# Column-attention score vectors cut into four uneven parts, with the opening of the projection pass rescheduled on ScalarE, VectorE and TensorE

A Trainium2 kernel in raw Bass, reviewed for correctness before it was run.

## The reference

~~~python
import numpy as np
import jax
import jax.numpy as jnp
def _softmax(x, axis=-1):
    return jax.nn.softmax(x, axis=axis)
def _gelu(x):
    return jax.nn.gelu(x, approximate=True)
def _silu(x):
    return jax.nn.silu(x)
def _sigmoid(x):
    return jax.nn.sigmoid(x)
def _layernorm(x, axis=-1, eps=1e-05):
    m = jnp.mean(x, axis=axis, keepdims=True)
    v = jnp.var(x, axis=axis, keepdims=True)
    return (x - m) / jnp.sqrt(v + eps)
def _scatter_add(tgt, idx, src, axis=0):
    return tgt.at[idx].add(src)
def _segment_sum(src, seg, n):
    return jax.ops.segment_sum(src, seg, n)
kernel_name = 'mk_conv_preact_d1_conv_nhwc384_r2_e948ff'
def setup_inputs(seed: int=0):
    np.random.seed(seed)
    _w = jnp.asarray
    def _rec_inputs():
        import jax
        import jax.numpy as jnp
        _gk = jax.random.key(seed)
        x = -9.26e-05 + 0.9999 * jax.random.normal(jax.random.fold_in(_gk, 1), (1, 128, 192, 192), jnp.float32)
        return x
    x = _rec_inputs()
    def _L0_conv_setup():
        import jax, jax.numpy as jnp
        import numpy as np
        N_HEAD = 12
        SCALING = 0.17677669529663687
        key = jax.random.key(seed)
        ks = jax.random.split(key, 6)
        B, R, C, E = (1, 128, 192, 192)
        s = 1.0 / np.sqrt(E)
        return {'x': jax.random.normal(ks[0], (B, R, C, E), dtype=jnp.float32), 'Wq': jax.random.normal(ks[1], (E, E), dtype=jnp.float32) * s, 'Wk': jax.random.normal(ks[2], (E, E), dtype=jnp.float32) * s, 'Wv': jax.random.normal(ks[3], (E, E), dtype=jnp.float32) * s, 'Wq_s': jax.random.normal(ks[4], (E, E), dtype=jnp.float32) * s, 'Wk_s': jax.random.normal(ks[5], (E, E), dtype=jnp.float32) * s, 'res_mask': jnp.ones((B, C), dtype=jnp.int32), 'seq_mask': jnp.ones((B, R), dtype=jnp.int32)}
    _L0_conv_all = _L0_conv_setup()
    _L0_conv_in = {k: v for k, v in _L0_conv_all.items() if k in ('Wq', 'Wk', 'Wv', 'Wq_s', 'Wk_s', 'res_mask', 'seq_mask')}
    del _L0_conv_all
    return {'x': x, 'L0_conv_Wq': _L0_conv_in['Wq'], 'L0_conv_Wk': _L0_conv_in['Wk'], 'L0_conv_Wv': _L0_conv_in['Wv'], 'L0_conv_Wq_s': _L0_conv_in['Wq_s'], 'L0_conv_Wk_s': _L0_conv_in['Wk_s'], 'L0_conv_res_mask': _L0_conv_in['res_mask'], 'L0_conv_seq_mask': _L0_conv_in['seq_mask']}
def reference(x, L0_conv_Wq, L0_conv_Wk, L0_conv_Wv, L0_conv_Wq_s, L0_conv_Wk_s, L0_conv_res_mask, L0_conv_seq_mask):
    import jax
    import jax.numpy as jnp
    def _L0_conv_ref(x, Wq, Wk, Wv, Wq_s, Wk_s, res_mask, seq_mask):
        import jax, jax.numpy as jnp
        import numpy as np
        N_HEAD = 12
        SCALING = 0.17677669529663687
        B, R, C, E = x.shape
        H = N_HEAD
        D = E // H
        NEG = jnp.finfo(x.dtype).min
        scale_s = 1.0 / np.sqrt(D)
        msa = jnp.transpose(x, (0, 2, 1, 3))
        q0 = msa[:, :, 0]
        Qs = (q0 @ Wq_s).reshape(B, C, 1, H, D)
        Qs = jnp.transpose(Qs, (0, 1, 3, 2, 4)) * scale_s
        Ks = (msa @ Wk_s).reshape(B, C, R, H, D)
        Ks = jnp.transpose(Ks, (0, 1, 3, 4, 2))
        QKs = Qs @ Ks
        QKs = jnp.where(seq_mask[:, None, None, None, :] == 0, NEG, QKs)
        sw = jax.nn.softmax(QKs, axis=-1)
        sw = jnp.transpose(sw, (0, 4, 1, 2, 3))
        scaling = SCALING / np.sqrt(C)
        Q = (x @ Wq).reshape(B, R, C, H, D) * scaling * sw
        K = (x @ Wk).reshape(B, R, C, H, D)
        V = (x @ Wv).reshape(B, R, C, H, D)
        QK = jnp.einsum('brihd,brjhd->bhij', Q, K)
        rm = res_mask[:, :, None] * res_mask[:, None, :]
        QK = jnp.where(rm[:, None, :, :] == 0, NEG, QK)
        attn = jax.nn.softmax(QK, axis=-1)
        out = jnp.einsum('bhij,brjhd->brihd', attn, V)
        return out.reshape(B, R, C, E)
    def _gn(v, G=32, eps=1e-05):
        B_, H_, W_, C_ = v.shape
        g = v.reshape(B_, H_, W_, G, C_ // G)
        m = jnp.mean(g, axis=(1, 2, 4), keepdims=True)
        s = jnp.var(g, axis=(1, 2, 4), keepdims=True)
        return ((g - m) / jnp.sqrt(s + eps)).reshape(v.shape)
    def _ln_c(v, eps=1e-06):
        m = jnp.mean(v, axis=-1, keepdims=True)
        s = jnp.var(v, axis=-1, keepdims=True)
        return (v - m) / jnp.sqrt(s + eps)
    def _ln_t(v, eps=1e-05):
        m = jnp.mean(v, axis=-1, keepdims=True)
        s = jnp.var(v, axis=-1, keepdims=True)
        return (v - m) / jnp.sqrt(s + eps)
    def _to_tokens(v):
        B_, H_, W_, C_ = v.shape
        return v.reshape(B_, H_ * W_, C_)
    def _from_tokens(t, like):
        return t.reshape(like.shape)
    x = x + _L0_conv_ref(_gn(x), L0_conv_Wq, L0_conv_Wk, L0_conv_Wv, L0_conv_Wq_s, L0_conv_Wk_s, L0_conv_res_mask, L0_conv_seq_mask)
    return x
_drawn_inputs = setup_inputs
def setup_inputs(seed=0):
    import zlib
    import numpy as np
    out = dict(_drawn_inputs(seed))
    spreads = {}
    factors = {'L0_conv_Wq': 8.0, 'L0_conv_Wk': 8.0, 'L0_conv_Wq_s': 8.0, 'L0_conv_Wk_s': 8.0}
    for name, (base, spread) in spreads.items():
        noise = np.random.default_rng([zlib.crc32(name.encode()), seed]).standard_normal(out[name].shape)
        drawn = base * np.exp(spread * noise) if base else spread * noise
        out[name] = jnp.asarray(drawn.astype(out[name].dtype))
    for name, factor in factors.items():
        out[name] = (out[name] * factor).astype(out[name].dtype)
    return out
~~~

## The kernel before

This version passed the check below.

Parts that the change does not touch are left out, as marked.

~~~python
import concourse.bass as bass
from concourse import mybir
from contextlib import ExitStack
fp32 = mybir.dt.float32
fp16 = mybir.dt.float16
int32 = mybir.dt.int32
ALU = mybir.AluOpType
ACT = mybir.ActivationFunctionType
AX = mybir.AxisListType
R, C, E, H = 128, 192, 192, 12
D = E // H
G, GC = 32, E // 32
P = 128
E1 = E - P
HALF = H // 2
EH = HALF * D
FMAX = 3.4028234663852886e38
EPS = 1e-5
U_SCALE = 0.125
SW_SCALE = 2.0
CI = 8
NQ = CI // 2
NCH = C // CI
CHUNK = CI * E
NSLOT = 6
CW = (2 * EH + E, 2 * EH)
RI = 16
NRC = R // RI
NV = HALF
CB = 16
NB_HI = C // CB
UG = 3
UJ = C // 2 // UG
WQ, WK, WV, WQS, WKS = range(5)
def row_column_attention(nc, x, wq, wk, wv, wqs, wks, res_mask, seq_mask, out):
    xs = x.rearrange("b r c e -> (b r) c e")
    outs = out.rearrange("b r c e -> (b r) c e")
    xt_dram = nc.dram_tensor("xt_scratch", [NCH, P, 3 * NQ * 2 * R], fp16, kind="Internal").ap()
    v0_dram = nc.dram_tensor("v0_scratch", [2, P, R, 2 * EH], fp16, kind="Internal").ap()
    v1_dram = nc.dram_tensor("v1_scratch", [2, 2, E1, R, EH], fp16, kind="Internal").ap()
    ctx = ExitStack()
    with ctx:
        def sb(name, shape, dt=fp32):
            return ctx.enter_context(nc.sbuf_tensor(name, shape, dt))
        def sem(name):
            return ctx.enter_context(nc.semaphore(name))
        BIG = sb("BIG", [P, C * E])
        HEADW = 2 * C * D
        AREA = HEADW // 4
        QK = BIG[:, :].bitcast(fp16).rearrange("p (k w n) -> p k w n", k=HALF, w=2)
        QA = QK[:, :, 0, :].rearrange("p k (n d) -> p k n d", d=D)
        KA = QK[:, :, 1, :].rearrange("p k (b d c) -> p k b d c", d=D, c=CB)
        RAW = BIG[:, :].rearrange("p (a n) -> p a n", n=AREA)
        def raw(c, t=None):
            a = (c % 2) * 3 * NQ
            lo, n = (a, 3 * NQ) if t is None else (a + t * NQ, NQ)
            return RAW[:, lo:lo + n, (c // 2) * P:(c // 2 + 1) * P]
        HW = HEADW // 2
        V0 = [BIG[:, k * HEADW:k * HEADW + RI * EH].bitcast(fp16).rearrange("p (r s e) -> p r s e", s=2, e=EH)
# ... lines 60 to 62 left out
        XO = [BIG[:, k * HEADW + HW:(k + 1) * HEADW] for k in range(HALF)]
        EXTRA = sb("EXTRA", [P, 15104])
        place = [0]
        def part(n):
            place[0] += n
            return EXTRA[:, place[0] - n:place[0]]
        U0 = part(C * H).bitcast(fp16).rearrange("p (a j s h) -> p a j s h", a=2, s=2, h=H)
        U1w = part(C * H)
# ... lines 71 to 73 left out
        SCL = part(C // 2)
        SCO = part(C // 2)
        EXPO = part(P)
        ring = place[0]
        TT = [part(CHUNK).bitcast(fp16) for _ in range(4)]
        at_vs = place[0]
        VS = [part(CHUNK).bitcast(fp16).rearrange("p (i h s e) -> p i h s e", h=2, s=2, e=EH) for _ in range(2)]
        row_i = part(C).bitcast(int32)
        XR = [EXTRA[:, ring + k * CHUNK:ring + (k + 1) * CHUNK] for k in range(NSLOT)]
        place[0] = 0
        WS = part(4 * E).rearrange("p (w t n) -> p w t n", w=2, t=2)
        QX = part(2 * E).rearrange("p (t n) -> p t n", t=2)
        GM = part(9 * P).rearrange("p (a b n) -> p a b n", a=3, b=3)
        place[0] = at_tq
        ST = part(3 * NCH * 6).rearrange("p (t c s) -> p t c s", t=3, c=NCH)
        DM = part(3 * 2 * NCH).rearrange("p (t k) -> p t k", t=3)
        DM2 = part(3 * 2 * NCH).rearrange("p (t k) -> p t k", t=3)
        MT = EXTRA[:, ring - 256:ring]
        M01 = EXTRA[:, 0:2 * C].rearrange("p (t n) -> p t n", t=2)
        NEG = EXTRA[:, 2 * C:4 * C].rearrange("p (t n) -> p t n", t=2)
        place[0] = 4 * C
        at_at = place[0]
        AT = part(HALF * 2 * C).bitcast(fp16).rearrange("p (h t n) -> p h t n", h=HALF, t=2)
        TQ1 = [EXTRA[:, at_at + k * 4 * EH:at_at + (k + 1) * 4 * EH] for k in range(4)]
        at_lg = place[0]
        LG = [part(2 * 256).rearrange("p (t n) -> p t n", t=2) for _ in range(2)]
        LLOW = [part(2 * C).rearrange("p (t n) -> p t n", t=2) for _ in range(2)]
        OLOW = [EXTRA[:, at_lg + k * 512:at_lg + (k + 1) * 512] for k in range(3)]
        XT = TT
        XO = XO + [EXTRA[:, at_vs:at_vs + HW], EXTRA[:, ring + 2 * CHUNK:ring + 2 * CHUNK + HW]]
        XO = [q.rearrange("p (t r e) -> p t r e", t=2, e=EH) for q in XO]
        SW = sb("SW", [P, C * H])
        W = SW[:, 0:9 * E].rearrange("p (w t n) -> p w t n", w=3, t=3)
        X0 = SW[:, 9 * E:11 * E].rearrange("p (t n) -> p t n", t=2)
        ones = SW[:, 11 * E:11 * E + P]
        QROW = SW[:, 6 * E:8 * E].rearrange("p (t n) -> p t n", t=2)
        QM0 = SW[:, 8 * E:8 * E + 2 * UJ * 8].rearrange("p (i h) -> p i h", h=8)
        QM1 = SW[:, 8 * E + 2 * UJ * 8:8 * E + 2 * UJ * H].rearrange("p (i h) -> p i h", h=4)
        WKT = sb("WKT", [P, 2 * 256])[:, :].rearrange("p (t n) -> p t n", t=2)
        WP = sb("WP", [P, 3, 2, sum(CW)], fp16)
# ... lines 114 to 132 left out
        PS = ctx.enter_context(nc.psum_tensor("PS", [P, 8, 512], fp32))
        GS = PS[:, 6, 2 * C:2 * C + 6].rearrange("p (b a) -> p b a", a=2)
        SCP = PS[:, 6, 0:NQ * 4 * H].rearrange("p (q s a h) -> p q s a h", q=NQ, s=2, a=2)
        STP = PS[0:CI * H, 7, 0:P]
        SWP = PS[:, 7, P:P + CI * H]
# ... lines 138 to 140 left out
        N_WEIGHTS = 3 * 4 + 2 * 2
        N_PARAMS = 2 + 1
# ... lines 143 to 197 left out
        s_kvl = [sem(f"kv_lows{h}") for h in range(2)]
        s_tq = [sem(f"weighted_q{h}") for h in range(2)]
        s_qh = [sem(f"q_highs{h}") for h in range(2)]
        s_ql = [sem(f"q_lows{h}") for h in range(2)]
# ... lines 202 to 217 left out
        s_out = [sem(f"out_stored{k}") for k in range(NRC)]
        def when(eng, s, value):
            if not isinstance(value, int) or value > 0:
                eng.wait_ge(s, value)
        NG0 = C // 2
        NG1 = C // 4
        TURNS = NCH // 4
        def v_stored(c):
            return sum(32 if b < P // CI else 64 for b in range(c % 2, c + 1, 2))
        TAKERS = []
        for c in range(NCH):
            if c % 2 == 0 and c // 2 < UG:
                TAKERS += [("u", c // 2, m) for m in range(2)]
            TAKERS += [("p", NQ * c + g) for g in range(NQ)]
        def pair_of_banks(taker):
            b = 2 * (TAKERS.index(taker) % 3)
            return PS[:, b:b + 2, :]
        def projected0(s):
            return pair_of_banks(("p", s))
        def score_vector(k, m, a):
            return pair_of_banks(("u", k, m))[:, a, 0:UJ * H].rearrange("p (j h) -> p j h", h=H)
        def wait_for_banks(eng, taker):
            r = TAKERS.index(taker)
            if r < 3:
                return
            last = TAKERS[r - 3]
            if last[0] == "u":
                eng.wait_ge(s_ul, 2 * last[1] + last[2] + 1)
            else:
                eng.wait_ge(s_kvl[0], last[1] + 1)
                if last[1] < NQ:
                    eng.wait_ge(s_tq[0], last[1] + 1)
        def wait_for_lows(eng, c):
# ... lines 251 to 253 left out
        def highs(c, t):
            return t + 1 if c == 0 else 3 + c
        def projected1(g):
            b = 2 * ((g + 3) % 4)
            return PS[:, b:b + 2, :].rearrange("p a (b n) -> p b a n", b=2)
        def k_pair(c, g, low):
            c0 = (c % 2) * CI + 2 * g
            return KA[:, :, c // 2 + low * NB_HI, :, c0:c0 + 2]
        def k_four(t, g, low):
            c0 = 4 * g % CB
            b = t * 2 + 4 * g // CB + low * NB_HI
            return KA[:, :, bass.ds(b, 1), :, c0:c0 + 4].rearrange("p k a d c -> p k (a d) c")
        def tq0(s):
            return TQ0[s % 4].rearrange("p (i k d) -> p i k d", i=2, d=D)
        def tq1(g):
            return TQ1[g % 4].rearrange("p (i k d) -> p i k d", i=4, d=D)
        W_PARTS = ((0, WQ, 0, EH), (EH, WK, 0, EH), (2 * EH, WV, 0, E),
                   (CW[0], WQ, EH, EH), (CW[0] + EH, WK, EH, EH))
        def score_groups(c):
            return ((c + 1) * NQ - 1) // UJ + 1
        EARLY_AV = 7
        def attended_bank(m):
            return (m + 6) % 8
        HP = HALF // 2
        BLOCK = [(0, 0), (0, 1), (1, 0), (1, 1), (0, 2), (1, 2)]
        BLOCK += [(n, hp) for n in range(2, NRC) for hp in range(HP)]
        NB = len(BLOCK)
        opens = [min(j for j in range(NB) if BLOCK[j][0] == n) for n in range(NRC)]
        closes = [max(j for j in range(NB) if BLOCK[j][0] == n) for n in range(NRC)]
        V_AT = [n % NV for n in range(NRC)]
        X_AT = list(range(NRC))
        def fill(at, h, n):
            return h * at.count(at[n]) + at[:n + 1].count(at[n])
        block = ctx.enter_context(nc.Block())
        @block.sync
        def _(sp):
# ... lines 290 to 307 left out
            def store_v(c):
                sp.wait_ge(s_kvl[0], NQ * (c + 1))
                for h in range(2):
                    if c < P // CI:
# ... lines 312 to 314 left out
                    else:
                        j0 = c * CI - P
                        for k in range(2):
                            sp.dma_start(v1_dram[h, k, j0:j0 + CI, :, :].rearrange("i r s -> r i s"),
                                         VS[c % 2][:, :, h, k, :]).then_inc(s_vs[c % 2], 16)
            for c in range(3):
# ... lines 321 to 436 left out
        def _(act):
# ... lines 438 to 477 left out
            nc.scalar.activation(spare, ident[:, 0:1], ACT.Exp)
            def normalise_x(c, tiles=range(3)):
                for t in tiles:
                    nc.scalar.activation(raw(c, t), raw(c, t), ACT.Identity, bias=abc[:, 3 + t:4 + t],
                                         scale=abc[:, t:t + 1]).then_inc(s_n, 1)
            def xn_high(c):
                when(act, s_pj[0], NQ * (c - 3))
                when(act, s_sp[c % 4], 16 * (c // 4))
                if 1 <= c < 5:
# ... lines 487 to 491 left out
                               ).then_inc(s_h, 1)
            def first_xn_high():
                to = TT[0].rearrange("p (t s q n) -> p s t q n", t=3, s=2, n=P)[:, 0, :, :, :]
                act.wait_ge(s_ab, 1)
                for t in range(3):
                    normalise_x(0, (t,))
                    act.wait_ge(s_n, t + 1)
                    nc.scalar.copy(to[:, t, :, :], raw(0, t)).then_inc(s_h, 1)
            def u_high(k):
                js = slice(k * UJ, (k + 1) * UJ)
                act.wait_ge(s_u, 2 * k + 1)
                when(act, s_const, 3)
                for a in range(2):
                    ins = nc.scalar.copy(U0[:, a, js, 0, :], score_vector(k, 0, a))
                ins.then_inc(s_uh, 1)
                act.wait_ge(s_u, 2 * k + 2)
                for a, rows in enumerate((slice(0, E1), slice(E1, P))):
                    ins = nc.scalar.copy(U1[rows, js, 0, a, :], score_vector(k, 1, a)[rows])
                ins.then_inc(s_uh, 1)
            def scores_low(c):
                act.wait_ge(s_sc, c + 1)
                when(act, s_se, c)
                nc.scalar.activation(SCL.rearrange("p (q n) -> p q n", q=NQ),
                                     SCP[:, :, 1, :, :].rearrange("p q a h -> p q (a h)"), ACT.Identity,
                                     bias=seqneg, scale=seqscale).then_inc(s_sl, 1)
# ... lines 517 to 524 left out
            def row_weights(c):
# ... lines 526 to 528 left out
                nc.scalar.mul(SW[:, c * CI * H:(c + 1) * CI * H], SWP, SW_SCALE).then_inc(s_sw, 1)
            def v_high0(c, g):
                s = NQ * c + g
                act.wait_ge(s_pj[0], s + 1)
                if g == 0 and c >= 2:
                    act.wait_ge(s_vs[c % 2], v_stored(c - 2))
                nc.scalar.copy(VS[c % 2][:, 2 * g:2 * g + 2, :, 0, :],
                               projected0(s)[:, :, 2 * EH:2 * EH + E].rearrange("p i (h e) -> p i h e", h=2)
                               ).then_inc(s_vh, 1)
            def q_high0(c, g):
                s = NQ * c + g
                act.wait_ge(s_tq[0], s + 1)
                nc.scalar.copy(QA[:, :, 2 * s:2 * s + 2, :], tq0(s).rearrange("p i k d -> p k i d")
                               ).then_inc(s_qh[0], 1)
            first_xn_high()
            u_high(0)
            xn_high(1)
            scores_low(0)
            exponent(0)
            normalise_weights(0)
            v_high0(0, 0)
            row_weights(0)
            v_high0(0, 1)
            q_high0(0, 0)
            xn_high(2)
            v_high0(0, 2)
            scores_low(1)
            q_high0(0, 1)
            v_high0(0, 3)
            exponent(1)
            normalise_weights(1)
            xn_high(3)
            q_high0(0, 2)
            row_weights(1)
            for c in range(1, NCH):
                if c + 3 < NCH:
                    xn_high(c + 3)
                v_high0(c, 0)
                q_high0(c - 1, NQ - 1)
                if c == 1:
                    scores_low(2)
                if c + 1 < NCH:
                    exponent(c + 1)
                if c + 4 < NCH:
                    normalise_x(c + 4, (0,))
                v_high0(c, 1)
                if c + 1 < NCH:
                    normalise_weights(c + 1)
                q_high0(c, 0)
                if c + 2 < NCH:
                    scores_low(c + 2)
                if c + 4 < NCH:
                    normalise_x(c + 4, (1,))
                v_high0(c, 2)
                q_high0(c, 1)
                if c + 1 < NCH:
                    row_weights(c + 1)
                if c + 4 < NCH:
                    normalise_x(c + 4, (2,))
                v_high0(c, 3)
                if c % 2 and (c + 1) // 2 < UG:
                    u_high((c + 1) // 2)
                q_high0(c, 2)
            q_high0(NCH - 1, NQ - 1)
            for h in range(2):
                def q_high1(n, g):
                    act.wait_ge(s_tq[1], n + 1)
                    nc.scalar.copy(QA[:, :, bass.ds(4 * n, 4), :], tq1(g).rearrange("p i k d -> p k i d")
                                   ).then_inc(s_qh[1], 1)
                def body(t):
                    for g in range(8):
# ... lines 600 to 629 left out
                def store_out(h, n):
                    k, rows, cols = X_AT[n], slice(n * RI, (n + 1) * RI), slice(h * EH, (h + 1) * EH)
                    act.wait_ge(s_ad[h], 2 * closes[n] + 1)
                    act.dma_start(outs[rows, 0:P, cols].rearrange("r i e -> i r e"), XO[k][:, 0, :, :]
                                 ).then_inc(s_out[k], 16)
                    act.wait_ge(s_lo[h], closes[n] + 1)
                    act.dma_start(outs[rows, P:C, cols].rearrange("r i e -> i r e"), XO[k][0:E1, 1, :, :]
                                 ).then_inc(s_out[k], 16)
                for j in range(NB):
# ... lines 639 to 642 left out
                    if j - 2 in closes:
                        store_out(h, closes.index(j - 2))
                store_out(h, NRC - 1)
        @block.vector
        def _(dve):
# ... lines 648 to 653 left out
            def statistics(c):
                dve.wait_ge(s_raw, c + 1)
                for t in range(3):
                    ins = v.bn_stats(ST[:, t, c, :], raw(c, t))
                return ins
            sv = ST.rearrange("p t c (a s) -> p t (c a) s", s=3)
            K = 2 * NCH
            n_sub = NQ * P // 2
            members = C * GC * R // n_sub
            first = CI * GC * R // n_sub
# ... lines 664 to 686 left out
            step(ins)
            step(v.tensor_tensor(DM, sv[:, :, :, 1], shift.unsqueeze(2).to_broadcast([P, 3, K]), ALU.subtract))
            v.tensor_reduce(s12[:, :, 0], DM, AX.X, ALU.add)
            step(v.tensor_tensor(DM2, DM, DM, ALU.mult))
            v.tensor_reduce(s3, sv[:, :, :, 2], AX.X, ALU.add)
            step(v.tensor_reduce(s2, DM2, AX.X, ALU.add))
            v.scalar_tensor_tensor(s12[:, :, 1], s2, float(n_sub), s3, ALU.mult, ALU.add).then_inc(s_st, 1)
            v.tensor_reduce(head8, ident[:, :].rearrange("p (h s) -> p h s", s=D), AX.X, ALU.add)
            dve.wait_ge(s_params, 16 * N_PARAMS)
            step(v.tensor_scalar(seq01, seq_i[:, :], 0, None, ALU.not_equal))
# ... lines 697 to 714 left out
            dve.wait_ge(s_x0t, 1)
            v.tensor_scalar(QX[:, 0, :], PS[:, 6, 0:C], abc[:, 0:1], abc[:, 3:4], ALU.mult, ALU.add)
            v.tensor_scalar(QX[0:E1, 1, :], PS[0:E1, 6, C:2 * C], abc[0:E1, 1:2], abc[0:E1, 4:5],
                            ALU.mult, ALU.add).then_inc(s_x0n, 1)
            def normalise_x(c):
                for t in range(3):
                    v.tensor_scalar(raw(c, t), raw(c, t), abc[:, t:t + 1], abc[:, 3 + t:4 + t],
                                    ALU.mult, ALU.add).then_inc(s_nd, 1)
            def queries_by_head(k):
                cols = slice(2 * k * UJ, 2 * (k + 1) * UJ)
                if k == 0:
                    dve.wait_ge(s_qs, 1)
                    dve.wait_ge(s_wl, len(W_PARTS))
                    q0, q1 = PS[:, 7, 0:C], PS[0:E1, 7, C:2 * C]
                else:
                    dve.wait_ge(s_qm, 2)
                    dve.wait_ge(s_u, 2 * k)
                    q0, q1 = QROW[:, 0, :], QROW[0:E1, 1, :]
                v.tensor_tensor(QM0, q0[:, cols].unsqueeze(2).to_broadcast([P, 2 * UJ, 8]),
                                head8.unsqueeze(1).to_broadcast([P, 2 * UJ, 8]), ALU.mult)
                v.tensor_tensor(QM1[0:E1], q1[:, cols].unsqueeze(2).to_broadcast([E1, 2 * UJ, 4]),
                                head8[0:E1, 0:4].unsqueeze(1).to_broadcast([E1, 2 * UJ, 4]),
                                ALU.mult).then_inc(s_qm, 1)
            def keep_queries():
                v.tensor_copy(QROW[:, 0, :], PS[:, 7, 0:C])
                v.tensor_copy(QROW[0:E1, 1, :], PS[0:E1, 7, C:2 * C]).then_inc(s_qm, 1)
            def first_low(c):
                tt = TT[c].rearrange("p (t s n) -> p t s n", t=3, s=2)
                dve.wait_ge(s_h, highs(c, 2))
                v.tensor_tensor(tt[:, 2, 1, :].rearrange("p (q n) -> p q n", n=P), raw(c, 2),
                                tt[:, 2, 0, :].rearrange("p (q n) -> p q n", n=P), ALU.subtract).then_inc(s_lf, 1)
            def u_low(k):
                js = slice(k * UJ, (k + 1) * UJ)
                dve.wait_ge(s_uh, 2 * k + 1)
                for a in range(2):
                    ins = v.tensor_tensor(U0[:, a, js, 1, :], score_vector(k, 0, a), U0[:, a, js, 0, :], ALU.subtract)
                ins.then_inc(s_ul, 1)
                dve.wait_ge(s_uh, 2 * k + 2)
                for a, rows in enumerate((slice(0, E1), slice(E1, P))):
                    ins = v.tensor_tensor(U1[rows, js, 1, a, :], score_vector(k, 1, a)[rows], U1[rows, js, 0, a, :],
                                          ALU.subtract)
                ins.then_inc(s_ul, 1)
            def score(c):
                dve.wait_ge(s_sl, c + 1)
                when(dve, s_stt, c)
                v.scalar_tensor_tensor(SCO.rearrange("p (q n) -> p q n", q=NQ),
                                       SCP[:, :, 0, :, :].rearrange("p q a h -> p q (a h)"), seqscale,
                                       SCL.rearrange("p (q n) -> p q n", q=NQ), ALU.mult, ALU.add).then_inc(s_se, 1)
            def score_max(c):
                dve.wait_ge(s_stt, c + 1)
                when(dve, s_sex, c)
                v.tensor_reduce(smx[0:CI * H, :], STP, AX.X, ALU.max, negate=True).then_inc(s_smx, 1)
            def invert_sums(c):
                dve.wait_ge(s_sex, c + 1)
                v.reciprocal(sinv[0:CI * H, :], ssum[0:CI * H, :]).then_inc(s_rs, 1)
            def k_high0(c, g):
                s = NQ * c + g
                dve.wait_ge(s_vh, s + 1)
                if s == 0:
                    wait_for_lows(dve, 1)
                v.tensor_copy(k_pair(c, g, 0), projected0(s)[:, :, EH:2 * EH].rearrange("p i (k d) -> p k d i", d=D)
                              ).then_inc(s_kh, 1)
            def weighted_q(c, g):
                s = NQ * c + g
                dve.wait_ge(s_vh, s + 1)
                when(dve, s_ql[0], s - 3)
# ... lines 781 to 783 left out
                v.tensor_tensor(tq0(s), projected0(s)[:, :, 0:EH].rearrange("p i (k d) -> p i k d", d=D),
                                swv.unsqueeze(3).to_broadcast([P, 2, HALF, D]), ALU.mult).then_inc(s_tq[0], 1)
            def kv_low0(c, g):
                s = NQ * c + g
                ps = projected0(s)
                vs = VS[c % 2][:, 2 * g:2 * g + 2, :, :, :]
                v.tensor_tensor(vs[:, :, :, 1, :],
                                ps[:, :, 2 * EH:2 * EH + E].rearrange("p i (h e) -> p i h e", h=2),
                                vs[:, :, :, 0, :], ALU.subtract)
                dve.wait_ge(s_kh, s + 1)
                v.tensor_tensor(k_pair(c, g, 1), ps[:, :, EH:2 * EH].rearrange("p i (k d) -> p k d i", d=D),
                                k_pair(c, g, 0), ALU.subtract).then_inc(s_kvl[0], 1)
            normalise_x(1)
            queries_by_head(0)
            first_low(0)
            keep_queries()
            u_low(0)
            normalise_x(2)
            first_low(1)
            score(0)
            score_max(0)
            invert_sums(0)
            for g in range(NQ):
                k_high0(0, g)
                kv_low0(0, g)
                weighted_q(0, g)
                if g == 1:
                    score(1)
                    first_low(2)
            score_max(1)
            normalise_x(3)
            invert_sums(1)
            normalise_x(4)
            for c in range(1, NCH):
                if c + 1 < NCH and c > 1:
                    score_max(c + 1)
                vectors = c % 2 and (c + 1) // 2 < UG
                for g in range(NQ):
                    k_high0(c, g)
                    weighted_q(c, g)
                    kv_low0(c, g)
                    if c == 1 and g == 0:
                        score(2)
                        score_max(2)
                    if g == 0 and c + 1 < NCH:
                        invert_sums(c + 1)
                    if g == 0 and vectors:
                        queries_by_head((c + 1) // 2)
                    if g == 1 and c + 2 < NCH:
                        score(c + 2)
                if vectors:
                    u_low((c + 1) // 2)
            dve.wait_ge(s_sc, NCH)
            dve.wait_ge(s_params, 16 * N_PARAMS)
            dve.wait_ge(s_res, 16 * 3)
            v.tensor_scalar(res01, res_i[:, :], 0, None, ALU.not_equal)
            step(v.tensor_scalar(row01, row_i, 0, None, ALU.not_equal))
            step(v.tensor_scalar(M01[:, 0, :], row01, res01[:, 0:1], None, ALU.mult))
            step(v.tensor_scalar(M01[:, 1, :], row01, res01[:, 1:2], None, ALU.mult))
            v.tensor_scalar(NEG[:, :, :], M01[:, :, :], -1.0, FMAX, ALU.add, ALU.mult)
            for h in range(2):
                def body(t):
                    for g in range(8):
# ... lines 847 to 851 left out
                        for b in range(2):
                            ins = v.tensor_tensor(tq1(g)[:, 2 * b:2 * b + 2, :, :],
                                                  ps[:, b, :, 0:EH].rearrange("p a (k d) -> p a k d", d=D),
                                                  swv[:, 2 * b:2 * b + 2, :].unsqueeze(3)
                                                  .to_broadcast([P, 2, HALF, D]), ALU.mult)
                        ins.then_inc(s_tq[1], 1)
                        kl, kh = (k_four(t, g, low).rearrange("p k d (b a) -> p k d b a", a=2) for low in (1, 0))
# ... lines 859 to 874 left out
                for k in range(HALF):
# ... lines 876 to 887 left out
                    step(v.tensor_reduce(lmx, lv, AX.X, ALU.max))
                    v.tensor_tensor(lv, lv, lmx.unsqueeze(2).to_broadcast([P, 2, C]),
                                    ALU.subtract).then_inc(s_ls[h], 1)
                    dve.wait_ge(s_le[h], k + 1)
                    step(v.tensor_reduce(lsum, lv, AX.X, ALU.add))
                    step(v.reciprocal(linv, lsum))
                    step(v.tensor_tensor(lg[:, :, C:256], lg[:, :, P:C],
                                         linv.unsqueeze(2).to_broadcast([P, 2, E1]), ALU.mult))
                    v.tensor_tensor(lv, lv, linv.unsqueeze(2).to_broadcast([P, 2, C]),
                                    ALU.mult).then_inc(s_at[h], 1)
                    if k:
                        attention_low(k - 1)
                attention_low(HALF - 1)
                for m in range(2 * NB):
                    (n, hp), t = BLOCK[m // 2], m % 2
                    if t == 0 and opens[n] == m // 2:
                        dve.wait_ge(s_xl[X_AT[n]], 32 * fill(X_AT, h, n))
                    rows = E1 if t else P
# ... lines 906 to 910 left out
        def _(pe):
            mm = nc.tensor.matmul
            tile_at = (slice(0, P), slice(P, 256), slice(E1, E))
            def group_members(t):
                pe.wait_ge(s_mt, 3)
# ... lines 916 to 920 left out
            def add_groups(s, n):
                for b in range(3):
                    for t in range(3):
                        ins = mm(GS[:, b, 0:n], GM[:, t, b, :], s[:, t:t + 1] if n == 1 else s[:, t, :],
                                 start=t == 0, stop=t == 2)
                return ins
            two = ident[:, :].bitcast(fp16)
            def keep_awake(n):
                for _ in range(n):
                    mm(PS[:, 0, 0:256], two[:, 0:P], two, start=True, stop=True)
            def x_transposes(c):
                pe.wait_ge(s_x[c % NSLOT], 16 * (c // NSLOT + 1))
                when(pe, s_raw, c - 1)
                for q in range(NQ):
                    for t in range(3):
                        at = q * 2 * E + t * P
# ... lines 937 to 939 left out
            pe.wait_ge(s_const, 2)
            keep_awake(12)
            for c in range(NCH):
                x_transposes(c)
# ... lines 944 to 966 left out
            nc.tensor.transpose(PS[:, 7, P:E], wk1[:, 0:P], ident[0:E1, 0:E1])
            nc.tensor.transpose(PS[:, 7, E:256], wk0[0:E1, 0:P], ident[0:E1, 0:E1])
            nc.tensor.transpose(PS[0:E1, 7, 256:384], wk0[:, P:E], ident[:, :])
            nc.tensor.transpose(PS[0:E1, 7, 384:448], wk1[:, P:E], ident[0:E1, 0:E1])
            nc.tensor.transpose(PS[0:E1, 7, 448:512], wk0[0:E1, P:E], ident[0:E1, 0:E1]).then_inc(s_wkt, 1)
            pe.wait_ge(s_raw, NCH)
            keep_awake(20)
            pe.wait_ge(s_st, 1)
            add_groups(s12, 2).then_inc(s_mm, 1)
            keep_awake(20)
            pe.wait_ge(s_x0n, 1)
            pe.wait_ge(s_wkr, 1)
            for m, (lo, n) in enumerate(((0, P), (P, E1))):
                po = PS[0:n, 7, m * C:(m + 1) * C]
                mm(po, WS[:, 0, 0, lo:lo + n], QX[:, 0, :], start=True, stop=False)
                ins = mm(po, WS[0:E1, 0, 1, lo:lo + n], QX[0:E1, 1, :], start=False, stop=True)
            ins.then_inc(s_qs, 1)
            def score_vectors(k):
                pe.wait_ge(s_qm, k + 2 if k else 1)
                pe.wait_ge(s_raw, NCH)
                for m in range(2):
                    wait_for_banks(pe, ("u", k, m))
                    for a in range(2):
                        po = score_vector(k, m, a)
                        e0 = P if m else a * E1
                        cols = slice(a, 2 * UJ, 2)
                        mm(po[:, :, 0:8], WKT[:, 0, e0:e0 + P], QM0[:, cols, :], start=True, stop=True)
                        ins = mm(po[:, :, 8:H], WKT[0:E1, 1, e0:e0 + P], QM1[0:E1, cols, :], start=True, stop=True)
                    ins.then_inc(s_u, 1)
            def scores(c):
                wait_for_lows(pe, c)
                pe.wait_ge(s_ul, 2 * score_groups(c))
                when(pe, s_se, c)
                tt = TT[c % 4].rearrange("p (t s n) -> p t s n", t=3, s=2)
                for q in range(NQ):
                    j, n = NQ * c + q, slice(q * P, (q + 1) * P)
                    for a, t in ((0, 0), (1, 2)):
                        mm(SCP[:, q, :, a, :], tt[:, t, 0, n], U0[:, a, j, :, :], start=q == 0 and a == 0,
                           stop=False, skip_group_check=True)
                        mm(SCP[:, q, 0, a, :], tt[:, t, 1, n], U0[:, a, j, 0, :], start=False, stop=False,
# ... lines 1007 to 1023 left out
            def full_rows(outs, xt, q, wc, first, last):
                for a, t in ((0, 0), (1, 2)):
                    for j, (s, w) in enumerate(((0, 0), (0, 1), (1, 0))):
                        ins = mm(outs[a], xt[:, t, s, q * P:(q + 1) * P], WP[:, t, w, wc], start=first and j == 0,
                                 stop=last and j == 2, skip_group_check=True)
                return ins
            def half_rows(outs, xt, q, wc, first, last):
                for j, (s, w) in enumerate(((0, 0), (0, 1), (1, 0))):
                    for a, rows in ((0, slice(0, E1)), (1, slice(E1, P))):
                        ins = mm(outs[a], xt[rows, 1, s, q * P:(q + 1) * P], WP[rows, 1, w, wc],
                                 start=first and j == 0, stop=last and j == 2, skip_group_check=True)
                return ins
            def project0(c, g):
                s = NQ * c + g
                wait_for_lows(pe, c)
                wait_for_banks(pe, ("p", s))
# ... lines 1040 to 1043 left out
                for j, part_of in enumerate(parts):
                    ins = part_of(outs, xt, g, slice(0, CW[0]), j == 0, j == 1)
                ins.then_inc(s_pj[0], 1)
            score_vectors(0)
            pe.wait_ge(s_wl, len(W_PARTS))
            project0(0, 0)
# ... lines 1050 to 1058 left out
            for c in range(1, NCH):
                project0(c, 0)
                if c == 1:
                    weights_back(1)
                    scores(2)
                if c + 1 < NCH:
                    scores_transposed(c + 1)
                project0(c, 1)
                if c + 2 < NCH:
                    scores(c + 2)
                project0(c, 2)
                if c + 1 < NCH:
                    weights_back(c + 1)
                project0(c, 3)
                if c % 2 and (c + 1) // 2 < UG:
                    score_vectors((c + 1) // 2)
            def project1(t):
                wc = slice(CW[0], CW[0] + CW[1])
                for b in range(4):
                    pe.wait_ge(s_xt[b], 16 * (t + 1))
                    xt = XT[b].rearrange("p (t s n) -> p t s n", t=3, s=2)
                    for g in (2 * b, 2 * b + 1):
                        when(pe, s_kvl[1], 8 * t + g - 3)
                        if isinstance(t, int) and g < 4:
                            pe.wait_ge(s_ad[0], 2 * NB - 6 + 2 * g)
                            pe.wait_ge(s_ol[0], NB - 3 + g)
                    parts = (full_rows, half_rows) if b % 2 == 0 else (half_rows, full_rows)
                    for j, part_of in enumerate(parts):
                        for g in (2 * b, 2 * b + 1):
                            for k in range(2):
                                outs = [projected1(g)[:, k, a, 0:CW[1]] for a in range(2)]
                                ins = part_of(outs, xt, 2 * (g % 2) + k, wc, j == 0 and k == 0, j == 1)
                            if j:
                                ins.then_inc(s_pj[1], 1)
            def attended(h, m):
# ... lines 1094 to 1102 left out
                for a in range(2):
# ... lines 1104 to 1107 left out
                    if t == 0:
                        high, low = slice(0, P), slice(C + E1, 2 * C)
                        terms = ((at[:, 0, high], v0[:, :, 0, :]), (at[:, 0, high], v0[:, :, 1, :]),
                                 (at[:, 0, low], v0[:, :, 0, :]), (at[:, 1, high], v1), (at[:, 1, low], v1))
                    else:
                        both = slice(P, 2 * P)
                        terms = ((at[:, 0, both], v0[:, :, 0, :]), (at[:, 0, both], v0[:, :, 1, :]),
                                 (at[:, 1, both], v1))
# ... lines 1116 to 1163 left out
_INS = ["x", "L0_conv_Wq", "L0_conv_Wk", "L0_conv_Wv", "L0_conv_Wq_s", "L0_conv_Wk_s",
        "L0_conv_res_mask", "L0_conv_seq_mask"]
def kernel(**inputs):
# ... lines 1167 to 1173 left out
    for name in _INS:
        a = _np.ascontiguousarray(inputs[name])
        arrays[f"in_{name}"] = a
        args.append(nc.dram_tensor(f"in_{name}", a.shape, _mybir.dt.from_np(a.dtype), kind="ExternalInput").ap())
    args.append(nc.dram_tensor("out_x", (1, R, C, E), _mybir.dt.float32, kind="ExternalOutput").ap())
# ... lines 1179 to 1182 left out
~~~

## The change

The score vectors U used to be made in three equal parts of 32 column pairs. They now come in four parts of 16, 32, 32 and 16, so the first scores need only a small first part, and later parts slot in after projections (1,1), (3,3) and (5,3). `TAKERS`, `score_groups` and the query staging follow the two tables `U_PARTS` and `U_AFTER`. The first chunk's work on ScalarE and VectorE is interleaved more tightly so that V/K evacuation fills the time spent waiting on the row softmax, and one PE warm-up burst is shortened.

~~~diff
--- before.py
+++ after.py
@@ -28,10 +28,11 @@
 NRC = R // RI
 NV = HALF
 CB = 16
 NB_HI = C // CB
-UG = 3
-UJ = C // 2 // UG
+U_PARTS = ((0, 16), (16, 32), (48, 32), (80, 16))
+U_AFTER = ((1, 1), (3, 3), (5, 3))
+UJ = 32
 WQ, WK, WV, WQS, WKS = range(5)
 def row_column_attention(nc, x, wq, wk, wv, wqs, wks, res_mask, seq_mask, out):
     xs = x.rearrange("b r c e -> (b r) c e")
     outs = out.rearrange("b r c e -> (b r) c e")
@@ -223,20 +224,21 @@
         NG1 = C // 4
         TURNS = NCH // 4
         def v_stored(c):
             return sum(32 if b < P // CI else 64 for b in range(c % 2, c + 1, 2))
-        TAKERS = []
+        TAKERS = [("u", 0, m) for m in range(2)]
         for c in range(NCH):
-            if c % 2 == 0 and c // 2 < UG:
-                TAKERS += [("u", c // 2, m) for m in range(2)]
-            TAKERS += [("p", NQ * c + g) for g in range(NQ)]
+            for g in range(NQ):
+                TAKERS += [("p", NQ * c + g)]
+                if (c, g) in U_AFTER:
+                    TAKERS += [("u", U_AFTER.index((c, g)) + 1, m) for m in range(2)]
         def pair_of_banks(taker):
             b = 2 * (TAKERS.index(taker) % 3)
             return PS[:, b:b + 2, :]
         def projected0(s):
             return pair_of_banks(("p", s))
         def score_vector(k, m, a):
-            return pair_of_banks(("u", k, m))[:, a, 0:UJ * H].rearrange("p (j h) -> p j h", h=H)
+            return pair_of_banks(("u", k, m))[:, a, 0:U_PARTS[k][1] * H].rearrange("p (j h) -> p j h", h=H)
         def wait_for_banks(eng, taker):
             r = TAKERS.index(taker)
             if r < 3:
                 return
@@ -269,9 +271,9 @@
             return TQ1[g % 4].rearrange("p (i k d) -> p i k d", i=4, d=D)
         W_PARTS = ((0, WQ, 0, EH), (EH, WK, 0, EH), (2 * EH, WV, 0, E),
                    (CW[0], WQ, EH, EH), (CW[0] + EH, WK, EH, EH))
         def score_groups(c):
-            return ((c + 1) * NQ - 1) // UJ + 1
+            return sum(j0 <= (c + 1) * NQ - 1 for j0, _ in U_PARTS)
         EARLY_AV = 7
         def attended_bank(m):
             return (m + 6) % 8
         HP = HALF // 2
@@ -497,9 +499,9 @@
                     normalise_x(0, (t,))
                     act.wait_ge(s_n, t + 1)
                     nc.scalar.copy(to[:, t, :, :], raw(0, t)).then_inc(s_h, 1)
             def u_high(k):
-                js = slice(k * UJ, (k + 1) * UJ)
+                js = slice(U_PARTS[k][0], sum(U_PARTS[k]))
                 act.wait_ge(s_u, 2 * k + 1)
                 when(act, s_const, 3)
                 for a in range(2):
                     ins = nc.scalar.copy(U0[:, a, js, 0, :], score_vector(k, 0, a))
@@ -540,26 +542,26 @@
                 act.wait_ge(s_tq[0], s + 1)
                 nc.scalar.copy(QA[:, :, 2 * s:2 * s + 2, :], tq0(s).rearrange("p i k d -> p k i d")
                                ).then_inc(s_qh[0], 1)
             first_xn_high()
+            xn_high(1)
             u_high(0)
-            xn_high(1)
             scores_low(0)
+            v_high0(0, 0)
+            xn_high(2)
             exponent(0)
             normalise_weights(0)
-            v_high0(0, 0)
+            v_high0(0, 1)
             row_weights(0)
-            v_high0(0, 1)
             q_high0(0, 0)
-            xn_high(2)
             v_high0(0, 2)
             scores_low(1)
             q_high0(0, 1)
-            v_high0(0, 3)
+            q_high0(0, 2)
+            xn_high(3)
             exponent(1)
             normalise_weights(1)
-            xn_high(3)
-            q_high0(0, 2)
+            v_high0(0, 3)
             row_weights(1)
             for c in range(1, NCH):
                 if c + 3 < NCH:
                     xn_high(c + 3)
@@ -576,8 +578,10 @@
                     normalise_weights(c + 1)
                 q_high0(c, 0)
                 if c + 2 < NCH:
                     scores_low(c + 2)
+                if (c, 1) in U_AFTER:
+                    u_high(U_AFTER.index((c, 1)) + 1)
                 if c + 4 < NCH:
                     normalise_x(c + 4, (1,))
                 v_high0(c, 2)
                 q_high0(c, 1)
@@ -585,10 +589,10 @@
                     row_weights(c + 1)
                 if c + 4 < NCH:
                     normalise_x(c + 4, (2,))
                 v_high0(c, 3)
-                if c % 2 and (c + 1) // 2 < UG:
-                    u_high((c + 1) // 2)
+                if (c, NQ - 1) in U_AFTER:
+                    u_high(U_AFTER.index((c, NQ - 1)) + 1)
                 q_high0(c, 2)
             q_high0(NCH - 1, NQ - 1)
             for h in range(2):
                 def q_high1(n, g):
@@ -720,21 +724,22 @@
                 for t in range(3):
                     v.tensor_scalar(raw(c, t), raw(c, t), abc[:, t:t + 1], abc[:, 3 + t:4 + t],
                                     ALU.mult, ALU.add).then_inc(s_nd, 1)
             def queries_by_head(k):
-                cols = slice(2 * k * UJ, 2 * (k + 1) * UJ)
+                j0, n = U_PARTS[k]
+                cols = slice(2 * j0, 2 * (j0 + n))
                 if k == 0:
                     dve.wait_ge(s_qs, 1)
                     dve.wait_ge(s_wl, len(W_PARTS))
                     q0, q1 = PS[:, 7, 0:C], PS[0:E1, 7, C:2 * C]
                 else:
                     dve.wait_ge(s_qm, 2)
                     dve.wait_ge(s_u, 2 * k)
                     q0, q1 = QROW[:, 0, :], QROW[0:E1, 1, :]
-                v.tensor_tensor(QM0, q0[:, cols].unsqueeze(2).to_broadcast([P, 2 * UJ, 8]),
-                                head8.unsqueeze(1).to_broadcast([P, 2 * UJ, 8]), ALU.mult)
-                v.tensor_tensor(QM1[0:E1], q1[:, cols].unsqueeze(2).to_broadcast([E1, 2 * UJ, 4]),
-                                head8[0:E1, 0:4].unsqueeze(1).to_broadcast([E1, 2 * UJ, 4]),
+                v.tensor_tensor(QM0[:, 0:2 * n], q0[:, cols].unsqueeze(2).to_broadcast([P, 2 * n, 8]),
+                                head8.unsqueeze(1).to_broadcast([P, 2 * n, 8]), ALU.mult)
+                v.tensor_tensor(QM1[0:E1, 0:2 * n], q1[:, cols].unsqueeze(2).to_broadcast([E1, 2 * n, 4]),
+                                head8[0:E1, 0:4].unsqueeze(1).to_broadcast([E1, 2 * n, 4]),
                                 ALU.mult).then_inc(s_qm, 1)
             def keep_queries():
                 v.tensor_copy(QROW[:, 0, :], PS[:, 7, 0:C])
                 v.tensor_copy(QROW[0:E1, 1, :], PS[0:E1, 7, C:2 * C]).then_inc(s_qm, 1)
@@ -743,9 +748,9 @@
                 dve.wait_ge(s_h, highs(c, 2))
                 v.tensor_tensor(tt[:, 2, 1, :].rearrange("p (q n) -> p q n", n=P), raw(c, 2),
                                 tt[:, 2, 0, :].rearrange("p (q n) -> p q n", n=P), ALU.subtract).then_inc(s_lf, 1)
             def u_low(k):
-                js = slice(k * UJ, (k + 1) * UJ)
+                js = slice(U_PARTS[k][0], sum(U_PARTS[k]))
                 dve.wait_ge(s_uh, 2 * k + 1)
                 for a in range(2):
                     ins = v.tensor_tensor(U0[:, a, js, 1, :], score_vector(k, 0, a), U0[:, a, js, 0, :], ALU.subtract)
                 ins.then_inc(s_ul, 1)
@@ -796,29 +801,36 @@
             normalise_x(1)
             queries_by_head(0)
             first_low(0)
             keep_queries()
+            first_low(1)
             u_low(0)
             normalise_x(2)
-            first_low(1)
             score(0)
+            k_high0(0, 0)
+            kv_low0(0, 0)
             score_max(0)
+            k_high0(0, 1)
+            kv_low0(0, 1)
             invert_sums(0)
-            for g in range(NQ):
-                k_high0(0, g)
-                kv_low0(0, g)
-                weighted_q(0, g)
-                if g == 1:
-                    score(1)
-                    first_low(2)
+            first_low(2)
+            weighted_q(0, 0)
+            k_high0(0, 2)
+            kv_low0(0, 2)
+            weighted_q(0, 1)
+            weighted_q(0, 2)
+            score(1)
+            normalise_x(3)
             score_max(1)
-            normalise_x(3)
+            k_high0(0, 3)
+            kv_low0(0, 3)
+            weighted_q(0, 3)
             invert_sums(1)
+            queries_by_head(1)
             normalise_x(4)
             for c in range(1, NCH):
                 if c + 1 < NCH and c > 1:
                     score_max(c + 1)
-                vectors = c % 2 and (c + 1) // 2 < UG
                 for g in range(NQ):
                     k_high0(c, g)
                     weighted_q(c, g)
                     kv_low0(c, g)
@@ -826,14 +838,14 @@
                         score(2)
                         score_max(2)
                     if g == 0 and c + 1 < NCH:
                         invert_sums(c + 1)
-                    if g == 0 and vectors:
-                        queries_by_head((c + 1) // 2)
+                    if g == 0 and (c, NQ - 1) in U_AFTER:
+                        queries_by_head(U_AFTER.index((c, NQ - 1)) + 1)
                     if g == 1 and c + 2 < NCH:
                         score(c + 2)
-                if vectors:
-                    u_low((c + 1) // 2)
+                    if (c, g) in U_AFTER:
+                        u_low(U_AFTER.index((c, g)) + 1)
             dve.wait_ge(s_sc, NCH)
             dve.wait_ge(s_params, 16 * N_PARAMS)
             dve.wait_ge(s_res, 16 * 3)
             v.tensor_scalar(res01, res_i[:, :], 0, None, ALU.not_equal)
@@ -972,9 +984,9 @@
             pe.wait_ge(s_raw, NCH)
             keep_awake(20)
             pe.wait_ge(s_st, 1)
             add_groups(s12, 2).then_inc(s_mm, 1)
-            keep_awake(20)
+            keep_awake(10)
             pe.wait_ge(s_x0n, 1)
             pe.wait_ge(s_wkr, 1)
             for m, (lo, n) in enumerate(((0, P), (P, E1))):
                 po = PS[0:n, 7, m * C:(m + 1) * C]
@@ -983,14 +995,15 @@
             ins.then_inc(s_qs, 1)
             def score_vectors(k):
                 pe.wait_ge(s_qm, k + 2 if k else 1)
                 pe.wait_ge(s_raw, NCH)
+                n = U_PARTS[k][1]
                 for m in range(2):
                     wait_for_banks(pe, ("u", k, m))
                     for a in range(2):
                         po = score_vector(k, m, a)
                         e0 = P if m else a * E1
-                        cols = slice(a, 2 * UJ, 2)
+                        cols = slice(a, 2 * n, 2)
                         mm(po[:, :, 0:8], WKT[:, 0, e0:e0 + P], QM0[:, cols, :], start=True, stop=True)
                         ins = mm(po[:, :, 8:H], WKT[0:E1, 1, e0:e0 + P], QM1[0:E1, cols, :], start=True, stop=True)
                     ins.then_inc(s_u, 1)
             def scores(c):
@@ -1065,14 +1078,16 @@
                     scores_transposed(c + 1)
                 project0(c, 1)
                 if c + 2 < NCH:
                     scores(c + 2)
+                if (c, 1) in U_AFTER:
+                    score_vectors(U_AFTER.index((c, 1)) + 1)
                 project0(c, 2)
                 if c + 1 < NCH:
                     weights_back(c + 1)
                 project0(c, 3)
-                if c % 2 and (c + 1) // 2 < UG:
-                    score_vectors((c + 1) // 2)
+                if (c, NQ - 1) in U_AFTER:
+                    score_vectors(U_AFTER.index((c, NQ - 1)) + 1)
             def project1(t):
                 wc = slice(CW[0], CW[0] + CW[1])
                 for b in range(4):
                     pe.wait_ge(s_xt[b], 16 * (t + 1))
~~~

## The check

The check is the build for the chip, then a run in the instruction-level simulator with its race detector on. The run must end, and the outputs must be finite and agree with the reference within bounds. The ways it can end:

A. it passes
B. a data race: two accesses to the same memory (SBUF, PSUM or DRAM) that nothing orders, a PSUM bank conflict among them
C. a semaphore race: a wait that different increments can meet, or an increment or clear that is not ordered with a wait and can change what the wait sees
D. deadlock or hang: instructions wait on each other for ever, whether the build finds the cycle, the simulator stops, or the run times out
E. NaN or inf turns up in an output or on the way
F. wrong values: finite, but they differ from the reference by more than the check allows
G. a read of memory that was never written or still holds another tile's data, or an access out of bounds
H. the build refuses the kernel: no space, an operand or instruction that the hardware rules do not allow, or a check of the builder such as low-precision accumulation
I. the chip stops the program with an error

## The review, before the run

**Part tables.** 16+32+32+16 = 96 pairs, which is all of C/2. `score_groups` gives 1 for c=0..3, 2 for c=4..11, 3 for c=12..19 and 4 from c=20. These match `U_PARTS`. From c=4 on, each `scores(c)` wait of `2 * score_groups(c)` on `s_ul` is met by `u_low` calls at (1,1), (3,3) and (5,3), well before those scores are issued; `scores(0)` to `scores(3)` need only `u_low(0)` in the opening.

**`s_qm` counts.** `queries_by_head(0)` gives 1, `keep_queries` gives 2, and parts 1 to 3 give 3, 4 and 5. `score_vectors(k)` waits for 1, then k+2. This is safe. `queries_by_head(k)` waits `s_u >= 2*k`, so QM0/QM1 are not overwritten while PE reads them.

**PSUM bank pairs.** The takers run u0, u0, p0..p5, u1, u1, p6.., with p15 at index 19, u2 at 20 and 21, and u3 at 30 and 31. PE emits in that order. `wait_for_banks` looks back three takers. For chunk 0 it also waits on `s_tq[0]`, which is still needed because `weighted_q` follows `kv_low0` there. This is safe.

**Aliases.**
- QROW is SW columns 1152..1535 and QM0/QM1 are 1536..2303. `row_weights` reaches column 1152 at c=12, long after part 3 at c=5.
- U0 overlays WS, QX and GM, whose readers precede `s_qs`.
- KA overlays raw(0) and raw(1). `first_low(1)` now precedes `k_high0(0, 0)` on VectorE, so `wait_for_lows(dve, 1)` can be met.
- `score(0)` still follows `keep_queries`, which protects bank 7 from the transposed scores.

**Opening schedule, the least trusted place.** The Trainium skill (PSUM page) states that the ScalarE and VectorE queues are strict FIFO. A blocked wait therefore holds back everything behind it.

VectorE now runs:
`score_max(0)`, `k_high0(0, 1)`, `kv_low0(0, 1)`, `invert_sums(0)`.

ScalarE now runs:
`v_high0(0, 0)`, `xn_high(2)`, `exponent(0)`, `normalise_weights(0)`, `v_high0(0, 1)`, `row_weights(0)`.

- `k_high0(0, 1)` has s=1 and executes `dve.wait_ge(s_vh, s + 1)`, so it needs `s_vh >= 2`.
- Each `v_high0` adds one to `s_vh`. `v_high0(0, 0)` brings it to 1, and the second increment comes from `v_high0(0, 1)`, which sits behind `normalise_weights(0)`.
- `normalise_weights(0)` is in an omitted range. It has to use `sinv`, which `invert_sums` writes with `.then_inc(s_rs, 1)`. After `weights_back` the (column, head) index lies on the free axis, and `row_weights` scales only by `SW_SCALE`. The per-partition normalisation must therefore happen here, behind a wait of `s_rs >= 1`.
- `invert_sums(0)` is queued on VectorE behind `k_high0(0, 1)`.

The cycle is closed. VectorE holds at `s_vh` = 1 waiting for 2, and ScalarE holds at `s_rs` = 0 waiting for 1. PE cannot break it, because a finished projection (0,1) only raises `s_pj[0]`.

In the old order `invert_sums(0)` came before every `k_high0`, so there was no cycle. The steady loop is also sound: `v_high0(c, 1)` precedes `normalise_weights(c + 1)`, and `invert_sums(c + 1)` follows g=0.

The same inversion appears a second time. `k_high0(0, 3)` needs `s_vh >= 4` and stands before `invert_sums(1)`, while `v_high0(0, 3)` stands after `normalise_weights(1)`.

**Before that point.** `u_high(0)`, `u_low(0)`, `scores_low(0)`, `score(0)`, `k_high0(0, 0)` and `score_max(0)` all have producers ahead of them. `xn_high(1)` and `xn_high(2)` are fed by `normalise_x(1)` and `normalise_x(2)` in time. No race or unwritten read shows earlier. Shapes with `2 * n` match on both operands, and nothing new should trouble the build.

The remaining doubt is the unseen body of `normalise_weights`. Without the `s_rs` wait, the earlier version would have raced on `sinv`.

Chances: A 5%, B 2%, C 1%, D 89%, E 0.5%, F 1%, G 0.5%, H 0.5%, I 0.5%.

Forecast: D.

## The result

The version deadlocked.

~~~text
DeadlockException: Deadlock detected!
simulate(): machine quiescent with 26 timeline(s) still parked — deadlock:
  core 0 I-113: parked on SemWait { wait: SyncWait { sync_type: semaphore, id: 146, ant_name: Some("first_xnT_low"), wait_mode: sem_ge_imm, wait_value: Some(3), wait_reg: None }, receive_overhead_ns: 0 }
  core 0 I-1191: parked on SemWait { wait: SyncWait { sync_type: semaphore, id: 157, ant_name: Some("row_sums_inverted"), wait_mode: sem_ge_imm, wait_value: Some(1), wait_reg: None }, receive_overhead_ns: 8 }
  core 0 I-1193: parked on DeviceAcquire { device: Engine { engine: Activation, component: WAIT_STAGE }, role: OTHER, parts: DeviceParts { mask: 65535, mode: 0 } }
  core 0 I-1195: parked on DeviceAcquire { device: Engine { engine: Activation, component: WAIT_STAGE }, role: OTHER, parts: DeviceParts { mask: 65535, mode: 0 } }
  core 0 I-2693: parked on SemWait { wait: SyncWait { sync_type: semaphore, id: 167, ant_name: Some("v_highs0"), wait_mode: sem_ge_imm, wait_value: Some(2), wait_reg: None }, receive_overhead_ns: 7 }
  core 0 I-2694: parked on DeviceAcquire { device: Engine { engine: DVE, component: WAIT_STAGE }, role: OTHER, parts: DeviceParts { mask: 65535, mode: 0 } }
  core 0 I-2696: parked on DeviceAcquire { device: Engine { engine: DVE, component: WAIT_STAGE }, role: OTHER, parts: DeviceParts { mask: 65535, mode: 0 } }
  core 0 I-2698: parked on DeviceAcquire { device: Engine { engine: DVE, component: WAIT_STAGE }, role: OTHER, parts: DeviceParts { mask: 65535, mode: 0 } }
  core 0 I-2700: parked on DeviceAcquire { device: Engine { engine: DVE, component: WAIT_STAGE }, role: OTHER, parts: DeviceParts { mask: 65535, mode: 0 } }
  core 0 I-2702: parked on DeviceAcquire { device: Engine { engine: DVE, component: WAIT_STAGE }, role: OTHER, parts: DeviceParts { mask: 65535, mode: 0 } }
  core 0 I-439: parked on SemWait { wait: SyncWait { sync_type: semaphore, id: 144, ant_name: Some("xnT_highs"), wait_mode: sem_ge_imm, wait_value: Some(6), wait_reg: None }, receive_overhead_ns: 35 }
  core 0 I-441: parked on DeviceAcquire { device: Engine { engine: Pool, component: WAIT_STAGE }, role: OTHER, parts: DeviceParts { mask: 65535, mode: 0 } }
  core 0 I-443: parked on DeviceAcquire { device: Engine { engine: Pool, component: WAIT_STAGE }, role: OTHER, parts: DeviceParts { mask: 65535, mode: 0 } }
  core 0 I-445: parked on DeviceAcquire { device: Engine { engine: Pool, component: WAIT_STAGE }, role: OTHER, parts: DeviceParts { mask: 65535, mode: 0 } }
[cut]
~~~

## The repair

A later version passed the same check. Against the failing version:

~~~diff
--- before.py
+++ after.py
@@ -543,30 +543,30 @@
                 nc.scalar.copy(QA[:, :, 2 * s:2 * s + 2, :], tq0(s).rearrange("p i k d -> p k i d")
                                ).then_inc(s_qh[0], 1)
             first_xn_high()
             xn_high(1)
             u_high(0)
             scores_low(0)
             v_high0(0, 0)
             xn_high(2)
             exponent(0)
+            v_high0(0, 1)
             normalise_weights(0)
-            v_high0(0, 1)
             row_weights(0)
             q_high0(0, 0)
             v_high0(0, 2)
             scores_low(1)
             q_high0(0, 1)
             q_high0(0, 2)
             xn_high(3)
             exponent(1)
+            v_high0(0, 3)
             normalise_weights(1)
-            v_high0(0, 3)
             row_weights(1)
             for c in range(1, NCH):
                 if c + 3 < NCH:
                     xn_high(c + 3)
                 v_high0(c, 0)
                 q_high0(c - 1, NQ - 1)
                 if c == 1:
                     scores_low(2)
                 if c + 1 < NCH:
@@ -817,20 +817,20 @@
             k_high0(0, 2)
             kv_low0(0, 2)
             weighted_q(0, 1)
             weighted_q(0, 2)
             score(1)
             normalise_x(3)
             score_max(1)
             k_high0(0, 3)
             kv_low0(0, 3)
+            invert_sums(1)
             weighted_q(0, 3)
-            invert_sums(1)
             queries_by_head(1)
             normalise_x(4)
             for c in range(1, NCH):
                 if c + 1 < NCH and c > 1:
                     score_max(c + 1)
                 for g in range(NQ):
                     k_high0(c, g)
                     weighted_q(c, g)
                     kv_low0(c, g)
~~~

## Which parts matter

Each of these was run through the same check:

- only the part of the repair at lines 552 to 553 (from `normalise_weights(0)`) of the failing version: deadlocked, as before
- only the part of the repair at lines 562 to 563 (from `normalise_weights(1)`) of the failing version: deadlocked, as before
- only the part of the repair at lines 826 to 827 (from `weighted_q(0, 3)`) of the failing version: deadlocked, as before
- the repair without its part at lines 552 to 553 (from `normalise_weights(0)`) of the failing version: deadlocked, as before
- the repair without its part at lines 562 to 563 (from `normalise_weights(1)`) of the failing version: deadlocked, as before
- the repair without its part at lines 826 to 827 (from `weighted_q(0, 3)`) of the failing version: passed the check

## Why

**Fault.** The new opening order on ScalarE and VectorE crosses two semaphores, at the row sums of chunk 0 and again at those of chunk 1.

**First cycle, each queue in code order.**

- ScalarE: `v_high0(0, 0)`, `xn_high(2)`, `exponent(0)`, `normalise_weights(0)`, `v_high0(0, 1)`.
- VectorE: `k_high0(0, 0)`, `kv_low0(0, 0)`, `score_max(0)`, `k_high0(0, 1)`, `kv_low0(0, 1)`, `invert_sums(0)`.

`k_high0(0, 1)` has s = 1, so `dve.wait_ge(s_vh, s + 1)` asks for 2. Only `v_high0` adds to `s_vh` in the printed code. `v_high0(0, 0)` makes it 1, and the second increment belongs to `v_high0(0, 1)`, which stands behind `normalise_weights(0)`.

`normalise_weights(0)` waits for the inverted sums. They come from `invert_sums(0)`, through `.then_inc(s_rs, 1)`, and that call stands behind `k_high0(0, 1)`. Each engine is therefore held before the instruction the other needs.

The message agrees. I-2693 is parked on "v_highs0" at 2, with the next instructions shown queued on DVE. I-1191 is parked on "row_sums_inverted" at 1, with I-1193 and I-1195 queued on Activation. The body of `normalise_weights` and most semaphore declarations are left out, so matching these names to `s_vh` and `s_rs` rests on names, values and position.

Two other waits are consequences.

- "xnT_highs" at 6 needs `xn_high(3)`: `first_xn_high` gives 3, then `xn_high(1)`, `xn_high(2)` and `xn_high(3)` give 4, 5 and 6. `xn_high(3)` is behind the blocked normalisation.
- "first_xnT_low" at 3 needs `first_low(2)`, which is behind `invert_sums(0)`.

**Second cycle.**

- ScalarE: `normalise_weights(1)`, then `v_high0(0, 3)`.
- VectorE: `k_high0(0, 3)`, `kv_low0(0, 3)`, `weighted_q(0, 3)`, `invert_sums(1)`.

`k_high0(0, 3)` needs `s_vh` at 4, which only `v_high0(0, 3)` supplies. `normalise_weights(1)` needs the second inversion. The printed stop never reached this cycle.

The version before the change avoided both. Its `invert_sums(0)` preceded every `k_high0`, and its `v_high0(0, 3)` preceded `normalise_weights(1)`.

**Repair.** Moving `v_high0(0, 1)` ahead of `normalise_weights(0)` breaks the first cycle, and moving `v_high0(0, 3)` ahead of `normalise_weights(1)` breaks the second. Each removes a circular wait rather than silencing the check, since the check passes with no wait weakened.

The runs show that both are needed. Either one alone deadlocked, and the repair without either deadlocked. The repair without the move of `invert_sums(1)` before `weighted_q(0, 3)` passed, so that move has nothing to do with the fault. It could not have cured it, because `invert_sums(1)` still follows `k_high0(0, 3)`.

The uneven parts, `TAKERS`, the bank waits and the shortened `keep_awake(10)` are unchanged by the repair and passed with it.

**Not settled.** The messages of the partial runs are not printed, so that the run with only the first move stopped in the second cycle is inferred from code order. The remaining entries of the printed message are cut. Whether the third move gains time is not run.

## On a chip

Yes, a chip would hang: the Trainium skill (PSUM page) says the ScalarE and VectorE queues are strict FIFO, so neither engine could pass its blocked wait, and its page on debugging hangs lists unsatisfiable semaphore waits as a cause of kernel hangs. The cycle itself rests on the code order; no chip run is shown.

## The review in hindsight

The review was right, in cause and in letter. The deciding step was listing the two new queues side by side and counting: "VectorE holds at `s_vh` = 1 waiting for 2, and ScalarE holds at `s_rs` = 0 waiting for 1." The tool printed exactly those two thresholds, 2 and 1.

It could not read `normalise_weights`, and it derived the hidden wait instead. The column-and-head index lies on the free axis after `weights_back`, and `row_weights` scales only by `SW_SCALE`, so the per-partition factor `sinv` has to be applied earlier. The message confirmed that wait.

It also reported the second inversion, at `k_high0(0, 3)` and `normalise_weights(1)`, which the first stop hides. The partial runs show that both had to be repaired. No real flaw stands out.

## What to carry to other kernels

When calls are reordered on two in-order engines that feed each other, write both queues in code order and, for each wait, check that its producer does not stand behind a wait that needs something later in the waiter's own queue. Repeat this for every hand-unrolled chunk: here two separate cycles existed, the printed stop came at the first, and curing either one alone still deadlocked. Where a helper's body is hidden, work out from the data it must consume which semaphore it has to wait on.
